# A change to a kernel

A Trainium2 kernel in raw Bass for eight cores. Each change is traced through the code before it is run; then its result is given, and at the end why.

## The inputs

From the reference program:

~~~python
kernel_name = 'mk_cond_seq_d1_seqx_r2_7b0f0c'
~~~

The reference program's inputs, by name, type and shape, before any split over the cores:

~~~text
x: float32 [2, 2048, 512]
cond_1024: float32 [2, 512]
L0_cond_ln1_w: float32 [512]
L0_cond_ln1_b: float32 [512]
L0_cond_ln2_w: float32 [512]
L0_cond_ln2_b: float32 [512]
L0_cond_ada_w: float32 [512, 3072]
L0_cond_ada_b: float32 [3072]
L0_cond_qkv_w: float32 [512, 1536]
L0_cond_qkv_b: float32 [1536]
L0_cond_proj_w: float32 [512, 512]
L0_cond_proj_b: float32 [512]
L0_cond_fc1_w: float32 [512, 2048]
L0_cond_fc1_b: float32 [2048]
L0_cond_fc2_w: float32 [2048, 512]
L0_cond_fc2_b: float32 [512]
~~~

## The kernel

This version passes the check below. Parts that the changes do not touch are left out, as marked.

~~~python
from contextlib import ExitStack
import numpy as np
import concourse.bass as bass
from concourse import mybir
F32 = mybir.dt.float32
F32R = mybir.dt.float32r
ALU = mybir.AluOpType
ACT = mybir.ActivationFunctionType
AX_X = mybir.AxisListType.X
NCORES = 8
P = 128
B, L, D = 2, 2048, 512
H, HD = 16, 32
FF = 4 * D
LN_EPS = 1e-5
KT = D // P
FT = FF // P
PER_ROW = NCORES // B
CH = L // PER_ROW
NCH = L // CH
TT = CH // P
HG = P // HD
NG = H // HG
NKT = L // P
SCALE = 1.0 / float(np.sqrt(np.float32(HD)))
NADA = 6
STACK = 3 * HD
PIECES = 3 * HG
C_COND, C_LN1W, C_LN1B, C_LN2W, C_LN2B = 0, 4, 8, 12, 16
C_ADAB = 20
C_QKVB = C_ADAB + NADA * KT
C_FC1B = C_QKVB + 3 * KT
N_COLS = C_FC1B + FT
OUT = []
# ... lines 35 to 43 left out
OUT.remove(("k", NCH - 1, 0))
OUT.insert(OUT.index(("v", NCH - 2, TT - 1)), ("k", NCH - 1, 0))
U = {item: u for u, item in enumerate(OUT)}
FIRST = [U[("k", c, 0)] for c in range(NCH)] + [len(OUT)]
KQ = [item for item in OUT if item[0] in "kq"]
NBANK = 3
NST = 4
FOUR_BANKS = 8
def slot(u):
    return u % (NBANK + 1) if u < FOUR_BANKS else u % NBANK
def turns_before(u):
    return [w for w in range(u) if slot(w) == slot(u)]
MXQ = HG * TT
MX = MXQ * NCH
AHEAD = 8
TURN_AT = NKT - 2
MX_COUNTS = (HG,) * TURN_AT + (2, AHEAD - 2)
RING = 4
LAG = 2
PAIRS, QUADS = NKT // 2, NKT // 4
LAST = NG - 1
EARLY = 4
def split_terms(a_hi, a_lo, b_hi, b_lo):
    return ((a_hi, b_hi), (a_hi, b_lo), (a_lo, b_hi))
def max_use(s, k):
    return (MX + 1) * s + k
def turn_use(s):
    return (MX + 1) * s + MX
MX_INSIDE = ((0,) * 11 + (2,), (2,) * 6 + (1, 1, 2, 1, 1, 2), (2,) * 13, (0, 0, 4, 4, 4, 4, 8))
def maxima_in_phase1(u):
    counts = [n for chunk in MX_INSIDE for n in chunk]
    at = sum(counts[:u])
    return [(m // MX, m % MX) for m in range(at, at + counts[u])]
HEADS = range(HG)
LAST_PAIRS = (0, 2, 4, 5)
LAST_PAIR_AT = {0: 4, 2: 8, 4: 12, 5: 16}
FIRST_DIRECT = 2
def paired(s, p):
    return s < LAST or p in LAST_PAIRS
def maxima_in_step(s, kt):
    if kt < TURN_AT:
        return [(s + 1, k) for k in range(AHEAD + sum(MX_COUNTS[:kt]), AHEAD + sum(MX_COUNTS[:kt + 1]))] if s + 1 < NG else []
    return [(s + 2, k) for k in range(sum(MX_COUNTS[TURN_AT:kt]), sum(MX_COUNTS[TURN_AT:kt + 1]))] if s + 2 < NG else []
def tile_at(c, pos):
    return pos - 2 if c == 0 else pos
def sum_units(s):
    return [(p, p % 2 == 1) for p in range(PAIRS)]
SUMS_AT = {p: 2 * p + 4 for p in range(PAIRS)}
DEN_AT, RECIP_AT, NORM_AT = 3, 6, 10
def pair_slot(s, p):
    return p % 4 if s < LAST else LAST_PAIRS.index(p)
def all_summed(s):
    return QUADS * (s + 1) if s < LAST else QUADS * LAST + 1
def overlay(nc, ctx, name, *layouts):
    made, size = {}, 0
    for layout in layouts:
        with ExitStack() as trial:
            for n, shape, dt in layout:
                made[n] = trial.enter_context(nc.sbuf_tensor(n, shape, dt))
        size = max(size, sum(int(np.prod(shape[1:])) for _, shape, _ in layout))
    ctx.enter_context(nc.sbuf_tensor(f"{name}_space", [P, size], F32))
    return made
def build(nc, ins, out):
    with ExitStack() as ctx:
        def sb(name, shape, dt=F32):
            return ctx.enter_context(nc.sbuf_tensor(name, shape, dt))
        def sem(name):
            return ctx.enter_context(nc.semaphore(name))
        k_dram = nc.dram_tensor("k_dram", [NG, NCH, P, 2, CH], F32)
        q_dram = nc.dram_tensor("q_dram", [NG, P, 2, CH], F32)
        rec_dram = nc.dram_tensor("rec_dram", [HG, CH], F32)
# ... lines 115 to 132 left out
        W = [P, KT, D]
# ... lines 134 to 139 left out
        r |= overlay(nc, ctx, "stack_b", [("ks1", full, F32R)],
                     [("wk_lo", W, F32R), ("wk_hi", W, F32R), ("wq_lo", W, F32R), ("wq_hi", W, F32R)],
                     [("wk_sp", [P, 2, KT, D], F32), ("ada2", W, F32), ("ada3", W, F32)],
                     [(f"w2_raw{n}", W, F32) for n in range(4)], [(f"w2_lo{n}", W, F32R) for n in range(4)])
        r |= overlay(nc, ctx, "values", [("vs", [P, NKT, D], F32)], [(f"w2_hi{n}", W, F32R) for n in range(4)])
        r |= overlay(nc, ctx, "query_stacks", [(f"qs{n}", [STACK + 1, HG, CH], F32R) for n in range(3)],
                     [("xm0", [P, D], F32), ("xm1", [P, D], F32), ("h32m0", W[:2] + [P], F32), ("h32m1", W[:2] + [P], F32),
# ... lines 147 to 167 left out
        st, part = [r[f"st{n}"] for n in range(NST)], r["part"]
        prob, pair = [r[f"prob{n}"] for n in range(RING)], [r[f"pair{n}"] for n in range(4)]
        aT, a_hi, a_lo, rec = r["aT"], r["a_hi"], r["a_lo"], r["rec"]
        wp_raw, wp_hi, wp_lo, xres, bp_bc, b2_bc = r["wp_raw"], r["wp_hi"], r["wp_lo"], r["xres"], r["bp_bc"], rec
# ... lines 172 to 176 left out
        bank = [ctx.enter_context(nc.psum_tensor(f"bank{n}", [P, CH], F32)) for n in range(8)]
# ... lines 178 to 197 left out
        w1_loaded = [sem(f"w1_loaded{n}") for n in range(4)]
        w2_loaded = [sem(f"w2_loaded{n}") for n in range(4)]
        out_stored = sem("out_stored")
        zeroed, pick_zeroed, consts_set, ident_done, ones_set = sem("zeroed"), sem("pick_zeroed"), sem("consts_set"), sem("ident_done"), sem("ones_set")
        expc_done, den_done, rden_done, silu_done, rep_done, pick_done = (sem(f"{n}_done") for n in ("expc", "den", "rden", "silu", "rep", "pick"))
        part_full, part_done, col_full, col_done = sem("part_full"), sem("part_done"), sem("col_full"), sem("col_done")
        mod_tmp, mod_done = sem("mod_tmp"), sem("mod_done")
        wk_hi_done, wk_lo_done, w_hi_done, w_lo_done = (sem(n) for n in ("wk_hi_done", "wk_lo_done", "w_hi_done", "w_lo_done"))
        b_rep_done, qkv_b_done = sem("b_rep_done"), sem("qkv_b_done")
        stats_done, mv_done, eps_done, rstd_done = sem("stats_done"), sem("mv_done"), sem("eps_done"), sem("rstd_done")
        xn_done, turned, hT_hi_done, hT_done = sem("xn_done"), sem("turned"), sem("hT_hi_done"), sem("hT_done")
        out_full, hi_done = sem("out_full"), sem("hi_done")
        out_free = [sem(f"out_free{n}") for n in range(NBANK + 1)]
        mx_full, mx_free, m16_done = sem("mx_full"), sem("mx_free"), sem("m16_done")
        s_full, exp_done, values_done, sums_done = sem("s_full"), sem("exp_done"), sem("values_done"), sem("sums_done")
        pool_pairs = sem("pool_pairs")
        o_copied, den_copied, rec_done, norm_done = sem("o_copied"), sem("den_copied"), sem("rec_done"), sem("norm_done")
        den_spread, rec_stored, rec_loaded, den_turned, rec_spread, rec_turned = sem("den_spread"), sem("rec_stored"), sem("rec_loaded"), sem("den_turned"), sem("rec_spread"), sem("rec_turned")
        wp_gated, wp_hi_done, wp_lo_done, res_biased = sem("wp_gated"), sem("wp_hi_done"), sem("wp_lo_done"), sem("res_biased")
        w1_hi_done, w1_lo_done = sem("w1_hi_done"), sem("w1_lo_done")
        w2_gated, w2_hi_done, w2_lo_done = sem("w2_gated"), sem("w2_hi_done"), sem("w2_lo_done")
        a_hi_done, a_hi_tiles, a_lo_done = sem("a_hi_done"), sem("a_hi_tiles"), sem("a_lo_done")
        proj_full, x1_done, xm_done, xm_turned, h32m_done = sem("proj_full"), sem("x1_done"), sem("xm_done"), sem("xm_turned"), sem("h32m_done")
        h2_hi_done, h2_done, f_full, g32_done, g_hi_done, g_done = (sem(n) for n in ("h2_hi_done", "h2_done", "f_full", "g32_done", "g_hi_done", "g_done"))
        fc2_done, acc_full, b2_gated, x1_biased, out_done = (sem(n) for n in ("fc2_done", "acc_full", "b2_gated", "x1_biased", "out_done"))
        def freed(u):
            return out_free[slot(u)], len(turns_before(u)) + 1
        def stored(n):
            kind, c, g = KQ[n]
            if (kind, c, g) == ("k", NCH - 1, 0):
                return k_loaded[0][c], 16 * PIECES
            return (k_stored[g], 16 * (c + 1)) if kind == "k" else (q_stored[g], 16)
        def score_bank(n):
            m = n - HG * NKT * LAST
            return ring_ps[n % NBANK] if m < 0 else (ring_ps + mx_ps)[m % (2 * NBANK)]
        def f_bank(f):
            return bank[f - 2] if 2 <= f < EARLY else f_ps[f % 2]
        def last_in_bank(f):
            return f - EARLY if f < EARLY + 2 else f - 2
        def turn_bank(n):
            return tr_first[n] if n < TT else tr_ps[n % 2]
        def pair_added(s, p, j):
            before = sum(paired(a, b) for a in range(NG) for b in range(PAIRS) if (a, b) < (s, p))
            return pool_pairs, HG * before + j + 1
        def add_pair(engine, s, p, j):
            n = PAIRS * s + pair_slot(s, p) if s == LAST else PAIRS * s + p
            if j == 0 and n >= 4:
                engine.wait_ge(sums_done, (n - 4) // 2 + 1)
            engine.wait_ge(exp_done, HG * (NKT * s + 2 * p + 1) + j + 1)
            engine.tensor_tensor(pair[pair_slot(s, p)][:, j, :], prob[2 * p % RING][:, j, :], prob[(2 * p + 1) % RING][:, j, :],
                                 ALU.add).then_inc(pool_pairs, 1)
        x_v = ins["x"].rearrange("(t p) d -> p t d", p=P)
        out_v = out.rearrange("(t p) d -> p t d", p=P)
        block = ctx.enter_context(nc.Block())
        @block.sync
        def _(sp):
            def load_x(h):
                if h >= 2:
                    sp.wait_ge(xn_done, 2 * h - 2)
                sp.dma_start(x_in[h % 2][:, :, :], x_v[:, 2 * h:2 * h + 2, :]).then_inc(x_loaded[h % 2], 16)
            def load_ada(n):
                sp.dma_start(ada[n][:, :, :], ins["ada_w"][n].rearrange("(k p) n -> p k n", p=P)).then_inc(ada_loaded[n], 16)
            def load_wk(n):
                half = slice(2 * n, 2 * n + 2)
                sp.dma_start(w_raw[0][:, half, :], ins["qkv_w"].rearrange("(k p) n -> p k n", p=P)[:, half, D:2 * D]).then_inc(wk_loaded[n], 16)
            def stage_out(n, u):
                kind, c, g = KQ[n]
                sp.wait_ge(*freed(u))
                dst = k_dram[g, c, :, :, :] if kind == "k" else q_dram[g, :, :, :]
                sp.dma_start(dst, st[n % NST][:, :, :].bitcast(F32)).then_inc(stored(n)[0], 16)
            def stack_k(n, u):
                _, c, g = KQ[n]
                sp.wait_ge(hi_done, n + 1)
                for at, half in enumerate((0, 0, 1)):
                    if half:
                        sp.wait_ge(*freed(u))
                    for j in range(HG):
                        sp.dma_start(ks[g][at * HD:(at + 1) * HD, j, c * CH:(c + 1) * CH].bitcast(F32),
                                     st[n % NST][j * HD:(j + 1) * HD, half, :].bitcast(F32)).then_inc(k_loaded[g][c], 16)
            def load_k(g, c):
                sp.wait_ge(k_stored[g], 16 * (c + 1))
                for at, half in enumerate((0, 0, 1)):
                    sp.dma_start(ks[g % 2][at * HD:(at + 1) * HD, :, c * CH:(c + 1) * CH].bitcast(F32),
                                 k_dram[g, c, :, half, :].rearrange("(j p) t -> p j t", p=HD)).then_inc(k_loaded[g][c], 16)
            def load_q(g):
                sp.wait_ge(q_stored[g], 16)
                for at, half in enumerate((0, 1, 0)):
                    sp.dma_start(qs[g % 3][at * HD:(at + 1) * HD, :, :].bitcast(F32),
                                 q_dram[g, :, half, :].rearrange("(j p) t -> p j t", p=HD)).then_inc(q_loaded[g], 16)
            def store_max(s):
                sp.wait_ge(mx_free, turn_use(s) + 1)
                sp.dma_start(qs[s % 3][STACK:STACK + 1, :, :].bitcast(F32).rearrange("o j (q p) -> o (j q) p", p=P),
                             mrow[:, :].bitcast(F32)).then_inc(m_loaded[s], 16)
            def invert(s):
                sp.wait_ge(den_copied, s + 1)
                sp.dma_start(den_flat[:, :], rec[0:P:HD, :].rearrange("j (r q) -> j r q", r=HD)).then_inc(den_spread, 16)
                sp.wait_ge(rec_done, s + 1)
                sp.dma_start(rec_dram[:, :].rearrange("j (r q) -> (j r) q", r=HD), rec_flat[:, :]).then_inc(rec_stored, 16)
                sp.wait_ge(rec_stored, 16 * (s + 1))
                sp.dma_start(rec[:, :], rec_dram[:, None, :].to_broadcast([HG, HD, CH])).then_inc(rec_loaded, 16)
# ... lines 298 to 363 left out
            def load_w1(n):
                sp.dma_start(w1_raw[n][:, :, :], ins["fc1_w"].rearrange("(k p) n -> p k n", p=P)[:, :, n * D:(n + 1) * D]).then_inc(w1_loaded[n], 16)
            def load_w2(n):
                sp.dma_start(w2_raw[n][:, :, :], ins["fc2_w"].rearrange("(f p) n -> p f n", p=P)[:, 4 * n:4 * n + 4, :]).then_inc(w2_loaded[n], 16)
# ... lines 368 to 371 left out
            sp.wait_ge(values_done, NKT * NG)
            sp.wait_ge(*pair_added(LAST, LAST_PAIRS[-1], HG - 1))
            for n in range(1, 4):
                load_w1(n)
# ... lines 376 to 382 left out
            sp.wait_ge(out_stored, 16 * TT)
        @block.gpsimd
        def _(pool):
            nc.gpsimd.memset(ident[:, :], 0.0).then_inc(zeroed, 1)
            nc.gpsimd.memset(minus_half[:, :], -0.5).then_inc(consts_set, 1)
            pool.wait_ge(zeroed, 1)
            nc.gpsimd.affine_select(out=ident[:, :], in_=ident[:, :], compare_op=ALU.not_equal, fill=1.0, base=0,
                                    pattern=[[-1, P]], channel_multiplier=1).then_inc(ident_done, 1)
            nc.gpsimd.memset(ones[:, :], 1.0).then_inc(consts_set, 1)
            def rstds(n, slot):
                pool.wait_ge(eps_done, n + 1)
                nc.gpsimd.tensor_tensor(rstd[:, slot:slot + 1], var_eps[:, slot:slot + 1], minus_half[:, :], ALU.pow).then_inc(rstd_done, 1)
            pool.wait_ge(consts_set, 1)
            for n in range(NKT):
                rstds(n, n % TT)
            for s in range(NG):
                for p in range(PAIRS):
                    if paired(s, p):
                        for j in range(HG):
                            add_pair(pool, s, p, j)
            for k in range(TT):
                rstds(NKT + k, k)
        @block.tensor
        def _(pe):
            def row_parts(dst, vec, mat, sem_):
                for k in range(KT):
                    last = nc.tensor.matmul(dst[k * HD:(k + 1) * HD, :], vec[:, k, :], mat[:, k, :], start=True, stop=True)
                last.then_inc(sem_, 1)
            def partials(dst, n, sem_):
                pe.wait_ge(ada_loaded[n], 16)
                row_parts(dst, silu_rep, ada[n], sem_)
            def columns(dst, n, sem_):
                for m in range(KT):
                    last = nc.tensor.matmul(dst[:, m:m + 1], part[:, n % 2, m * P:(m + 1) * P], pick4[:, 0:1], start=True, stop=True)
                last.then_inc(sem_, 1)
            def transposes(n):
                pe.wait_ge(xn_done, n + 1)
                if n >= TT:
                    pe.wait_ge(hT_done, n - 1)
                for j in range(KT):
                    last = nc.tensor.transpose(turn_bank(n)[:, j, :], xn[n % 2][:, j * P:(j + 1) * P], ident[:, :])
                last.then_inc(turned, 1)
            def maximum(s, k):
# ... lines 426 to 428 left out
                if j == 0 and q == 0:
                    pe.wait_ge(k_loaded[s][c], 16 * PIECES if (s, c) == (0, NCH - 1) else 48)
                n = max_use(s, k)
                if n >= NBANK:
                    pe.wait_ge(mx_free, n - NBANK + 1)
                elif n == 1:
                    pe.wait_ge(qkv_b_done, 3)
                elif n == 2:
                    pe.wait_ge(*freed(FOUR_BANKS - 1))
                nc.tensor.matmul(mx_ps[n % NBANK][:, :], qs[s % 3][0:STACK, j, q * P:(q + 1) * P],
                                 ks[s % 2][0:STACK, j, c * CH:(c + 1) * CH], start=True, stop=True).then_inc(mx_full, 1)
            def turn_max(s):
                n = turn_use(s)
                pe.wait_ge(m16_done, s + 1)
                pe.wait_ge(mx_free, n - NBANK + 1)
                nc.tensor.transpose(mx_ps[n % NBANK][0:MXQ, 0:P], m16[:, :], ident[:, :]).then_inc(mx_full, 1)
            def output(u, halfway=None):
# ... lines 446 to 449 left out
                if kind == "part":
                    if i > 2:
                        pe.wait_ge(out_full, u)
                    partials(dst, i, out_full)
                elif kind == "sum":
                    pe.wait_ge(*freed(U[("part", c, i)]))
                    if i in (2, 5):
# ... lines 457 to 459 left out
                else:
                    if u == FIRST[c]:
                        pe.wait_ge(hT_done, TT * (c + 1))
                    if c == 0 and (kind, i) in (("q", 0), ("v", 0)):
                        pe.wait_ge(w_lo_done, "kqv".index(kind))
                    w = "kqv".index(kind)
                    inner = maxima_in_phase1(u)
# ... lines 467 to 491 left out
            def early_ada(at, n):
                if at >= 1:
                    pe.wait_ge(part_done, at)
                partials(mx_ps[0], n, part_full)
            def early_bias(at, n):
                pe.wait_ge(part_done, at)
                pe.wait_ge(b_rep_done, 1)
                if n >= 1:
                    pe.wait_ge(w_loaded[n], 16)
                row_parts(mx_ps[0], mod_b_rep, w_raw[n], part_full)
            def early_columns(at):
                pe.wait_ge(part_done, at + 1)
                if at in (1, 2):
                    pe.wait_ge(col_done, at)
                elif at >= 3:
                    pe.wait_ge(qkv_b_done, at - 2)
                columns(mx_ps[1], at, col_full)
            def keep_busy(count):
                for _ in range(count):
                    nc.tensor.matmul(ring_ps[0][:, 0:P], ident[:, :], ident[:, :], start=True, stop=True)
# ... lines 512 to 525 left out
            def first_terms(u, k):
                f = slice(u * P, (u + 1) * P)
                for n, (lhs, rhs) in enumerate(split_terms(w_hi[0][:, k, f], w_lo[0][:, k, f], hT_hi[0][:, k, :], hT_lo[0][:, k, :])):
                    last = nc.tensor.matmul(ring_ps[u][:, :], lhs, rhs, start=(k == 0 and n == 0), stop=(k == KT - 1 and n == 2))
                if k == KT - 1:
                    last.then_inc(out_full, 1)
# ... lines 532 to 541 left out
            for u, (kind, c, i) in enumerate(OUT):
                if u >= 2:
                    output(u, halfway=(lambda u=u: early_columns(u)) if u <= 4 else None)
                if u in (2, 3):
                    early_bias(u + 1, u - 1)
# ... lines 547 to 550 left out
            def score(s, kt, j):
                n = HG * (NKT * s + kt) + j
                m = n - HG * NKT * LAST
                if m >= 2 * NBANK:
                    pe.wait_ge(exp_done, n - 2 * NBANK + 1)
                elif m >= NBANK:
                    pe.wait_ge(mx_free, turn_use(LAST) + 1)
                elif n < NBANK:
                    for u in range(len(OUT) - NBANK, len(OUT)):
                        if u % NBANK == n:
                            pe.wait_ge(*freed(u))
                else:
                    pe.wait_ge(exp_done, n - NBANK + 1)
                nc.tensor.matmul(score_bank(n)[:, :], ks[s % 2][:, j, kt * P:(kt + 1) * P], qs[s % 3][:, j, :],
                                 start=True, stop=True).then_inc(s_full, 1)
            def values(s, kt):
                if kt == 0 and s >= 1:
                    pe.wait_ge(o_copied, s)
                pe.wait_ge(exp_done, HG * (NKT * s + kt + 1))
                for j in range(HG):
                    f = slice(s * P + j * HD, s * P + (j + 1) * HD)
                    last = nc.tensor.matmul(o_ps[j * HD:(j + 1) * HD, :], vs[:, kt, f], prob[kt % RING][:, j, :],
                                            start=(kt == 0), stop=(kt == NKT - 1))
                last.then_inc(values_done, 1)
            def key_sums(s, p, ends):
                if p == 0 and s >= 1:
                    pe.wait_ge(den_copied, s)
                pe.wait_ge(*pair_added(s, p, HG - 1))
                for j in range(HG):
                    last = nc.tensor.matmul(den_ps[j * HD:(j + 1) * HD, :], ones[:, :], pair[pair_slot(s, p)][:, j, :],
                                            start=(s < LAST and p == 0), stop=(s < LAST and (p, ends) == sum_units(s)[-1]))
                if ends:
                    last.then_inc(sums_done, 1)
            def direct_sums(kt):
                if kt == FIRST_DIRECT:
                    pe.wait_ge(den_copied, LAST)
                for j in range(HG):
                    last = nc.tensor.matmul(den_ps[j * HD:(j + 1) * HD, :], ones[:, :], prob[kt % RING][:, j, :],
                                            start=(kt == FIRST_DIRECT), stop=(kt == NKT - 1))
                if kt == NKT - 1:
                    last.then_inc(sums_done, 1)
            def values_last(kt):
                pe.wait_ge(exp_done, HG * (NKT * LAST + kt + 1))
                if not paired(LAST, kt // 2):
                    direct_sums(kt)
                values(LAST, kt)
            def narrow(s, kt):
                if kt < LAG and s >= 1:
                    values(s - 1, NKT - 2)
                    values(s - 1, NKT - 1)
                for n in (kt - 2, kt - 1):
                    if n >= 0 and s == LAST:
                        values_last(n)
                    elif n >= 0:
                        values(s, n)
                for p in range(PAIRS):
                    if s < LAST and SUMS_AT[p] == kt:
                        key_sums(s, p, p % 2 == 1)
                    if s >= 1 and SUMS_AT[p] == NKT + kt:
                        key_sums(s - 1, p, p % 2 == 1)
                    if s == LAST and p in LAST_PAIRS and LAST_PAIR_AT[p] == kt:
                        key_sums(s, p, False)
            def proj(k, g):
                tok = slice(k * P, (k + 1) * P)
                for n, (lhs, rhs) in enumerate(split_terms(a_hi[:, g, tok], a_lo[:, g, tok], wp_hi[:, g, :], wp_lo[:, g, :])):
                    last = nc.tensor.matmul(proj_ps[k][:, :], lhs, rhs, start=(g == 0 and n == 0), stop=(g == LAST and n == 2))
                return last
            for s in range(NG):
                pe.wait_ge(m_loaded[s], 16)
                if s == 1:
                    pe.wait_ge(ones_copied, 16)
                if s == 0:
                    pe.wait_ge(ones_set, 32)
                    pe.wait_ge(consts_set, 2)
                for kt in range(NKT):
                    todo = maxima_in_step(s, kt)
                    turning = s + 1 < NG and kt == TURN_AT
                    for j in range(HG):
                        part_j = todo[len(todo) * j // HG:len(todo) * (j + 1) // HG] if not turning else todo if j == HG - 1 else []
                        behind = turning or kt % 2 == 0 and j in (1, 2)
                        if not behind:
# ... lines 632 to 643 left out
            def turn_den():
                pe.wait_ge(den_copied, NG)
                for q in range(TT):
                    last = nc.tensor.transpose(den_turn[:, q, :], rec[:, q * P:(q + 1) * P], ident[:, :])
                last.then_inc(den_turned, 1)
            def turn_rec():
                pe.wait_ge(rec_spread, 1)
                for q in range(TT):
                    last = nc.tensor.transpose(rec_ps[:, q * P:(q + 1) * P], rec[:, q * P:(q + 1) * P], ident[:, :])
                last.then_inc(rec_turned, 1)
            def proj_last(k):
                pe.wait_ge(a_lo_done, LAST + k + 1)
                proj(k, LAST).then_inc(proj_full, 1)
            def turn_m(k):
                pe.wait_ge(xm_done, k + 1)
                if k == 0:
                    pe.wait_ge(o_copied, NG)
                if k >= 2:
                    pe.wait_ge(h32m_done, k - 1)
                for j in range(KT):
                    last = nc.tensor.transpose(tr_ps[k % 2][:, j, :], xm[k % 2][:, j * P:(j + 1) * P], ident[:, :])
                last.then_inc(xm_turned, 1)
            values_last(NKT - 2)
            key_sums(LAST, LAST_PAIRS[-1], False)
            values_last(NKT - 1)
            def fc1(f, half=None):
                if half is None:
                    if f % 4 == 0:
                        pe.wait_ge(w1_lo_done, f // 4 + 1)
                    pe.wait_ge(g32_done, last_in_bank(f) + 1)
                    tok = slice(0, CH)
                else:
                    tok = slice(half * CH // 2, (half + 1) * CH // 2)
                n, at = f // 4, slice(f % 4 * P, (f % 4 + 1) * P)
                for k in range(KT):
                    for m, (lhs, rhs) in enumerate(split_terms(w1_hi[n][:, k, at], w1_lo[n][:, k, at], h2_hi[:, k, tok], h2_lo[:, k, tok])):
                        last = nc.tensor.matmul(f_bank(f)[:, tok], lhs, rhs, start=(k == 0 and m == 0), stop=(k == KT - 1 and m == 2))
                if half != 0:
                    last.then_inc(f_full, 1)
# ... lines 683 to 697 left out
            def early_fc1(f):
                if f == 0:
                    pe.wait_ge(w1_lo_done, 1)
                    pe.wait_ge(norm_done, LAST + TT)
                    pe.wait_ge(h2_done, 2)
                if f >= 2:
                    pe.wait_ge(x1_done, f - 1)
                fc1(f, 0)
# ... lines 706 to 740 left out
        def _(act):
            def upper_h(n):
                c, tok = n // TT, slice(n % TT * P, (n % TT + 1) * P)
                act.wait_ge(turned, n + 1)
                if n % TT == 0 and c >= 1:
                    act.wait_ge(out_full, max(FIRST[c - 1], 1))
                nc.scalar.activation(hT_hi[c % 2][:, :, tok], turn_bank(n)[:, :, :], ACT.Copy).then_inc(hT_hi_done, 1)
            def copy_part(at):
                act.wait_ge(part_full, at + 1)
                if at >= 2:
                    act.wait_ge(col_full, at - 1)
                nc.scalar.activation(part[:, at % 2, :], mx_ps[0][:, :], ACT.Copy).then_inc(part_done, 1)
            act.wait_ge(cols_loaded, 16)
            nc.scalar.activation(expc[:, :], cols[:, C_COND:C_COND + KT], ACT.Exp, scale=-1.0).then_inc(expc_done, 1)
            def upper(n):
                act.wait_ge(w_loaded[n], 16)
                act.wait_ge(mod_done, 1)
                for k in range(KT):
                    nc.scalar.activation(w_hi[n][:, k, :], w_raw[n][:, k, :], ACT.Identity, scale=mod_w[:, 0, k:k + 1]).then_inc(w_hi_done, 1)
            def upper_k():
                act.wait_ge(mod_done, 1)
                for k in range(KT):
                    act.wait_ge(wk_loaded[k // 2], 16)
                    nc.scalar.activation(w_hi[0][:, k, :], w_raw[0][:, k, :], ACT.Identity, scale=mod_w[:, 0, k:k + 1]).then_inc(wk_hi_done, 1)
# ... lines 765 to 773 left out
            for u, (kind, c, i) in enumerate(OUT):
                src = out_ps[slot(u)]
                if kind in "kq":
                    n = KQ.index((kind, c, i))
                    act.wait_ge(out_full, u + 1)
                    if n >= NST:
                        act.wait_ge(*stored(n - NST))
                    act.wait_ge(qkv_b_done, 1 if kind == "k" else 2)
                    at = (KT if kind == "k" else 0) + i
                    nc.scalar.activation(st[n % NST][:, 0, :], src[:, :], ACT.Identity, bias=qkv_b[:, at:at + 1]).then_inc(hi_done, 1)
# ... lines 784 to 798 left out
            def exponential(s, kt, j):
                n = NKT * s + kt
                act.wait_ge(s_full, HG * n + j + 1)
                if n >= RING:
                    act.wait_ge(values_done, n - RING + 1)
                    if paired((n - RING) // NKT, (n - RING) % NKT // 2):
                        act.wait_ge(*pair_added((n - RING) // NKT, (n - RING) % NKT // 2, j))
                nc.scalar.activation(prob[kt % RING][:, j, :], score_bank(HG * n + j)[:, :], ACT.Exp, scale=SCALE).then_inc(exp_done, 1)
            def copy_outputs(s):
                act.wait_ge(values_done, NKT * (s + 1))
                nc.scalar.activation(aT[:, s, :], o_ps[:, :], ACT.Copy).then_inc(o_copied, 1)
            def upper1(n):
                act.wait_ge(w1_loaded[n], 16)
                if n == 1:
                    act.wait_ge(sums_done, all_summed(LAST))
                nc.scalar.activation(w1_hi[n][:, :, :], w1_raw[n][:, :, :], ACT.Copy).then_inc(w1_hi_done, 1)
            def copy_denominators(s):
                act.wait_ge(sums_done, all_summed(s))
                if s >= 1:
                    act.wait_ge(norm_done, s)
                nc.scalar.activation(rec[:, :], den_ps[:, :], ACT.Copy).then_inc(den_copied, 1)
# ... lines 820 to 829 left out
            def upper_a(k):
                act.wait_ge(norm_done, LAST + k + 1)
                act.wait_ge(qkv_b_done, 3)
                tok, at = slice(k * P, (k + 1) * P), 2 * KT + LAST
                nc.scalar.activation(a_hi[:, LAST, tok], aT[:, LAST, tok], ACT.Identity, bias=qkv_b[:, at:at + 1]).then_inc(a_hi_tiles, 1)
            def upper2(n):
                act.wait_ge(w2_gated, n + 1)
                if n == 0:
                    act.wait_ge(values_done, NKT * NG)
                nc.scalar.activation(w2_hi[n][:, :, :], w2_raw[n][:, :, :], ACT.Copy).then_inc(w2_hi_done, 1)
            def upper_m(k):
                act.wait_ge(xm_turned, k + 1)
                if k >= 2:
                    act.wait_ge(h2_done, k - 1)
                for j in range(KT):
                    last = nc.scalar.activation(h32m[k % 2][:, j, :], tr_ps[k % 2][:, j, :], ACT.Identity,
                                                bias=mod_b[:, 1, j:j + 1], scale=mod_w[:, 1, j:j + 1])
                last.then_inc(h32m_done, 1)
                act.wait_ge(h32m_done, k + 1)
                nc.scalar.activation(h2_hi[:, :, k * P:(k + 1) * P], h32m[k % 2][:, :, :], ACT.Copy).then_inc(h2_hi_done, 1)
# ... lines 850 to 868 left out
        def _(dve):
            def tile_stats(n, x, slot):
                nc.vector.bn_stats(stats[:, slot, :], x).then_inc(stats_done, 1)
                dve.wait_ge(stats_done, n + 1)
                nc.vector.tensor_copy(scrap[:, 0:2], cols[:, 0:2])
                nc.vector.bn_aggr(mv[:, slot, :], stats[:, slot, :]).then_inc(mv_done, 1)
                dve.wait_ge(mv_done, n + 1)
                nc.vector.tensor_scalar(var_eps[:, slot:slot + 1], mv[:, slot, 1:2], LN_EPS, None, ALU.add).then_inc(eps_done, 1)
            def x_stats(n):
                dve.wait_ge(x_loaded[n // 2 % 2], 16 * (n // 4 + 1))
                tile_stats(n, x_in[n // 2 % 2][:, n % 2, :], n % TT)
            def normalise(n):
                dve.wait_ge(rstd_done, n + 1)
                if n >= 2:
                    dve.wait_ge(turned, n - 1)
                slot = n % TT
                nc.vector.tensor_scalar(xn[n % 2][:, :], x_in[n // 2 % 2][:, n % 2, :], mv[:, slot, 0:1], rstd[:, slot:slot + 1],
                                        ALU.subtract, ALU.mult).then_inc(xn_done, 1)
            def lower_h(n):
                c, tok = n // TT, slice(n % TT * P, (n % TT + 1) * P)
                dve.wait_ge(hT_hi_done, n + 1)
                nc.vector.tensor_tensor(hT_lo[c % 2][:, :, tok], turn_bank(n)[:, :, :], hT_hi[c % 2][:, :, tok].bitcast(F32),
                                        ALU.subtract).then_inc(hT_done, 1)
            def lower(n):
                if n == 2:
                    dve.wait_ge(part_full, 5)
                for k in range(KT):
                    dve.wait_ge(w_hi_done, KT * (n - 1) + k + 1)
                    last = nc.vector.scalar_tensor_tensor(w_lo[n][:, k, :], w_raw[n][:, k, :], mod_w[:, 0, k:k + 1], w_hi[n][:, k, :].bitcast(F32),
                                                          ALU.mult, ALU.subtract)
                last.then_inc(w_lo_done, 1)
            def lower_k(k):
                dve.wait_ge(wk_hi_done, k + 1)
                nc.vector.scalar_tensor_tensor(w_lo[0][:, k, :], w_raw[0][:, k, :], mod_w[:, 0, k:k + 1], w_hi[0][:, k, :].bitcast(F32),
                                               ALU.mult, ALU.subtract).then_inc(wk_lo_done, 1)
            def modulation_scale(n):
                lw = (C_LN1W, C_LN2W)[n]
                nc.vector.scalar_tensor_tensor(mod_w[:, n, :], mod[:, 2 * n + 1, :], 1.0, cols[:, lw:lw + KT], ALU.add, ALU.mult).then_inc(mod_done, 1)
            def modulation_shift(n):
                lb = (C_LN1B, C_LN2B)[n]
                nc.vector.scalar_tensor_tensor(mod_t[:, n, :], mod[:, 2 * n + 1, :], 1.0, cols[:, lb:lb + KT], ALU.add, ALU.mult).then_inc(mod_tmp, 1)
                dve.wait_ge(mod_tmp, n + 1)
                nc.vector.tensor_tensor(mod_b[:, n, :], mod_t[:, n, :], mod[:, 2 * n, :], ALU.add).then_inc(mod_done, 1)
            def maximum(s, k):
                n = max_use(s, k)
                c, jq = k // MXQ, k % MXQ
                dve.wait_ge(mx_full, n + 1)
                nc.vector.tensor_reduce(mpart[:, jq, c:c + 1], mx_ps[n % NBANK][:, :], AX_X, ALU.max).then_inc(mx_free, 1)
            def combine(s):
                dve.wait_ge(mx_free, max_use(s, MX - 1) + 1)
                nc.vector.tensor_reduce(m16[:, :], mpart[:, :, :], AX_X, ALU.max).then_inc(m16_done, 1)
            def negate(s):
                n = turn_use(s)
                dve.wait_ge(mx_full, n + 1)
                if s >= 1:
                    dve.wait_ge(m_loaded[s - 1], 16)
                nc.vector.tensor_scalar(mrow[:, :], mx_ps[n % NBANK][0:MXQ, 0:P], -1.0, None, ALU.mult).then_inc(mx_free, 1)
# ... lines 926 to 930 left out
            dve.wait_ge(expc_done, 1)
            nc.vector.tensor_scalar(den[:, :], expc[:, :], 1.0, None, ALU.add).then_inc(den_done, 1)
            dve.wait_ge(den_done, 1)
            nc.vector.reciprocal(rden[:, :], den[:, :]).then_inc(rden_done, 1)
# ... lines 935 to 939 left out
            def modulation_column(at, n):
                dve.wait_ge(col_full, at + 1)
                nc.vector.tensor_tensor(mod[:, n, :], mx_ps[1][:, 0:KT], cols[:, C_ADAB + n * KT:C_ADAB + (n + 1) * KT], ALU.add).then_inc(col_done, 1)
                dve.wait_ge(col_done, at + 1)
            def bias_column(at, n):
                dve.wait_ge(col_full, at + 1)
                nc.vector.tensor_tensor(qkv_b[:, n * KT:(n + 1) * KT], mx_ps[1][:, 0:KT], cols[:, C_QKVB + n * KT:C_QKVB + (n + 1) * KT], ALU.add).then_inc(qkv_b_done, 1)
            x_stats(0)
            x_stats(1)
# ... lines 949 to 969 left out
            for u, (kind, c, i) in enumerate(OUT):
# ... lines 971 to 982 left out
                if kind in "kq":
# ... lines 984 to 986 left out
                    nc.vector.scalar_tensor_tensor(st[n % NST][:, 1, :], src[:, :], qkv_b[:, col:col + 1], st[n % NST][:, 0, :].bitcast(F32),
                                                   ALU.add, ALU.subtract).then_inc(out_free[b], 1)
                elif kind == "sum":
                    dve.wait_ge(out_full, u + 1)
                    if i in (2, 5):
                        dve.wait_ge(bc_loaded, 32)
                        nc.vector.tensor_tensor(gates[:, i // 3, :], src[:, :], gates[:, i // 3, :], ALU.add).then_inc(out_free[b], 1)
                    else:
                        nc.vector.tensor_tensor(mod[:, i - 1, :], src[:, 0:KT], cols[:, C_ADAB + i * KT:C_ADAB + (i + 1) * KT], ALU.add).then_inc(out_free[b], 1)
                    if i == 4:
                        dve.wait_ge(*freed(u))
# ... lines 998 to 1007 left out
            def reciprocals(s):
                dve.wait_ge(den_spread, 16 * (s + 1))
                nc.vector.reciprocal(rec_flat[:, :], den_flat[:, :]).then_inc(rec_done, 1)
            def late_work():
                def gate_wp():
                    dve.wait_ge(wp_loaded, 16)
                    nc.vector.tensor_tensor(wp_raw[:, :, :], wp_raw[:, :, :], gates[:, 0:1, :].to_broadcast([P, KT, D]), ALU.mult).then_inc(wp_gated, 1)
                def gate_bias():
                    dve.wait_ge(tail_loaded, 32)
                    nc.vector.tensor_tensor(bp_bc[:, :], bp_bc[:, :], gates[:, 0, :], ALU.mult).then_inc(res_biased, 1)
                def add_bias():
                    dve.wait_ge(res_biased, 1)
                    nc.vector.tensor_tensor(xres[:, :, :], xres[:, :, :], bp_bc[:, :].rearrange("p (o d) -> p o d", o=1).to_broadcast([P, TT, D]), ALU.add).then_inc(res_biased, 1)
                def wp_upper():
                    dve.wait_ge(wp_gated, 1)
                    nc.vector.tensor_copy(wp_hi[:, :, :], wp_raw[:, :, :]).then_inc(wp_hi_done, 1)
                def wp_lower():
                    dve.wait_ge(wp_hi_done, 1)
                    nc.vector.tensor_tensor(wp_lo[:, :, :], wp_raw[:, :, :], wp_hi[:, :, :].bitcast(F32), ALU.subtract).then_inc(wp_lo_done, 1)
                def w1_upper():
                    dve.wait_ge(w1_loaded[0], 16)
                    nc.vector.tensor_copy(w1_hi[0][:, :, :], w1_raw[0][:, :, :]).then_inc(w1_hi_done, 1)
                def w1_lower():
                    dve.wait_ge(w1_hi_done, 1)
                    nc.vector.tensor_tensor(w1_lo[0][:, :, :], w1_raw[0][:, :, :], w1_hi[0][:, :, :].bitcast(F32), ALU.subtract).then_inc(w1_lo_done, 1)
                def split_a(g):
                    at = 2 * KT + g
                    dve.wait_ge(norm_done, g + 1)
                    dve.wait_ge(res_biased, 2)
                    dve.wait_ge(qkv_b_done, 3)
                    nc.vector.tensor_scalar(a_hi[:, g, :], aT[:, g, :], qkv_b[:, at:at + 1], None, ALU.add).then_inc(a_hi_done, 1)
                    dve.wait_ge(a_hi_done, g + 1)
                    nc.vector.scalar_tensor_tensor(a_lo[:, g, :], aT[:, g, :], qkv_b[:, at:at + 1], a_hi[:, g, :].bitcast(F32),
                                                   ALU.add, ALU.subtract).then_inc(a_lo_done, 1)
                return {4: [gate_wp, wp_upper, wp_lower], 5: [gate_bias, add_bias], 6: [w1_upper], 9: [w1_lower, lambda: split_a(0)],
                        14: [lambda: split_a(1)], 15: [lambda: split_a(2)]}
# ... lines 1044 to 1061 left out
            def normalise_a(k):
                tok = slice(k * P, (k + 1) * P)
                nc.vector.tensor_tensor(aT[:, LAST, tok], aT[:, LAST, tok], rec_ps[:, tok], ALU.mult).then_inc(norm_done, 1)
            def lower_a(k):
                tok, at = slice(k * P, (k + 1) * P), 2 * KT + LAST
                dve.wait_ge(a_hi_tiles, k + 1)
                nc.vector.scalar_tensor_tensor(a_lo[:, LAST, tok], aT[:, LAST, tok], qkv_b[:, at:at + 1], a_hi[:, LAST, tok].bitcast(F32),
                                               ALU.add, ALU.subtract).then_inc(a_lo_done, 1)
            def residual(k):
                dve.wait_ge(proj_full, k + 1)
                dve.wait_ge(res_biased, 2)
                nc.vector.tensor_tensor(xres[:, k, :], proj_ps[k][:, :], xres[:, k, :], ALU.add).then_inc(x1_done, 1)
                dve.wait_ge(x1_done, k + 1)
                tile_stats(NKT + k, xres[:, k, :], k)
            def normalise_m(k):
                dve.wait_ge(rstd_done, NKT + k + 1)
                if k >= 2:
                    dve.wait_ge(xm_turned, k - 1)
                nc.vector.tensor_scalar(xm[k % 2][:, :], xres[:, k, :], mv[:, k, 0:1], rstd[:, k:k + 1], ALU.subtract, ALU.mult).then_inc(xm_done, 1)
            def split_m(k):
                tok = slice(k * P, (k + 1) * P)
                dve.wait_ge(h2_hi_done, k + 1)
                nc.vector.tensor_tensor(h2_lo[:, :, tok], h32m[k % 2][:, :, :], h2_hi[:, :, tok].bitcast(F32), ALU.subtract).then_inc(h2_done, 1)
# ... lines 1085 to 1092 left out
            def lower2(n):
                dve.wait_ge(w2_hi_done, n + 1)
                nc.vector.tensor_tensor(w2_lo[n][:, :, :], w2_raw[n][:, :, :], w2_hi[n][:, :, :].bitcast(F32), ALU.subtract).then_inc(w2_lo_done, 1)
            def lower1(n):
                dve.wait_ge(w1_hi_done, n + 1)
                nc.vector.tensor_tensor(w1_lo[n][:, :, :], w1_raw[n][:, :, :], w1_hi[n][:, :, :].bitcast(F32), ALU.subtract).then_inc(w1_lo_done, 1)
            def quarter1(k):
                dve.wait_ge(w1_hi_done, 2)
                done = nc.vector.tensor_tensor(w1_lo[1][:, k, :], w1_raw[1][:, k, :], w1_hi[1][:, k, :].bitcast(F32), ALU.subtract)
                if k == KT - 1:
                    done.then_inc(w1_lo_done, 1)
            def gate_w2(n):
                dve.wait_ge(w2_loaded[n], 16)
                nc.vector.tensor_tensor(w2_raw[n][:, :, :], w2_raw[n][:, :, :], gates[:, 1:2, :].to_broadcast([P, 4, D]), ALU.mult).then_inc(w2_gated, 1)
            def gate_b2():
                dve.wait_ge(b2_loaded, 16)
                nc.vector.tensor_tensor(b2_bc[:, :], b2_bc[:, :], gates[:, 1, :], ALU.mult).then_inc(b2_gated, 1)
            def add_b2(k):
                dve.wait_ge(b2_gated, 1)
                dve.wait_ge(xm_done, k + 1)
                nc.vector.tensor_tensor(xres[:, k, :], xres[:, k, :], b2_bc[:, :], ALU.add).then_inc(x1_biased, 1)
            for k in range(TT):
                normalise_a(k)
# ... lines 1116 to 1150 left out
            for k in range(TT):
                dve.wait_ge(acc_full, k + 1)
                dve.wait_ge(x1_biased, k + 1)
                nc.vector.tensor_tensor(xres[:, k, :], acc_ps[k][:, :], xres[:, k, :], ALU.add).then_inc(out_done, 1)
_COLUMNS = ("ln1_w", "ln1_b", "ln2_w", "ln2_b", "ada_b", "qkv_b", "fc1_b")
_WHOLE = ("qkv_w", "ada_b", "proj_w", "proj_b", "fc1_w", "fc2_w", "fc2_b")
def build_program(nc, shapes):
    ins = {name: nc.dram_tensor(f"in_{name}", shape, F32, kind="ExternalInput").ap() for name, shape in shapes.items()}
    out = nc.dram_tensor("out_0", (CH, D), F32, kind="ExternalOutput").ap()
    build(nc, ins, out)
# ... lines 1161 to 1182 left out
~~~

## The check

Each version is built for the chip and then run in the instruction-level simulator with its race detector on. The run must end, and the outputs must be finite and agree with the reference within bounds. A version can fail by a data race, a semaphore race, a deadlock, NaN or inf, wrong values, a read of memory that it has not written, or a refusal by the build. The simulator fills memory that was never written with NaN and refuses most reads of bytes that still belong to an earlier tile.

## Change 1, to the kernel above

~~~diff
--- before.py
+++ after.py
@@ -76,7 +76,7 @@
     return [(m // MX, m % MX) for m in range(at, at + counts[u])]
 HEADS = range(HG)
 LAST_PAIRS = (0, 2, 4, 5)
-LAST_PAIR_AT = {0: 4, 2: 8, 4: 12, 5: 16}
+LAST_PAIR_AT = {2: 10, 4: 12, 5: 16}
 FIRST_DIRECT = 2
 def paired(s, p):
     return s < LAST or p in LAST_PAIRS
@@ -86,14 +86,15 @@
     return [(s + 2, k) for k in range(sum(MX_COUNTS[TURN_AT:kt]), sum(MX_COUNTS[TURN_AT:kt + 1]))] if s + 2 < NG else []
 def tile_at(c, pos):
     return pos - 2 if c == 0 else pos
-def sum_units(s):
-    return [(p, p % 2 == 1) for p in range(PAIRS)]
-SUMS_AT = {p: 2 * p + 4 for p in range(PAIRS)}
+ADDED_TO = {0: 1, 2: 3, 4: 5}
+LAST_ADDED_TO = {0: 2}
+SUMS_AT = {1: 10, 3: 14, 6: 16, 5: 18, 7: 18}
+SUMMED = list(SUMS_AT)
 DEN_AT, RECIP_AT, NORM_AT = 3, 6, 10
 def pair_slot(s, p):
     return p % 4 if s < LAST else LAST_PAIRS.index(p)
 def all_summed(s):
-    return QUADS * (s + 1) if s < LAST else QUADS * LAST + 1
+    return len(SUMMED) * (s + 1) if s < LAST else len(SUMMED) * LAST + 1
 def overlay(nc, ctx, name, *layouts):
     made, size = {}, 0
     for layout in layouts:
@@ -210,7 +211,7 @@
         out_free = [sem(f"out_free{n}") for n in range(NBANK + 1)]
         mx_full, mx_free, m16_done = sem("mx_full"), sem("mx_free"), sem("m16_done")
         s_full, exp_done, values_done, sums_done = sem("s_full"), sem("exp_done"), sem("values_done"), sem("sums_done")
-        pool_pairs = sem("pool_pairs")
+        pool_pairs, pairs_joined = sem("pool_pairs"), [sem(f"pairs_joined{n}") for n in range(len(ADDED_TO))]
         o_copied, den_copied, rec_done, norm_done = sem("o_copied"), sem("den_copied"), sem("rec_done"), sem("norm_done")
         den_spread, rec_stored, rec_loaded, den_turned, rec_spread, rec_turned = sem("den_spread"), sem("rec_stored"), sem("rec_loaded"), sem("den_turned"), sem("rec_spread"), sem("rec_turned")
         wp_gated, wp_hi_done, wp_lo_done, res_biased = sem("wp_gated"), sem("wp_hi_done"), sem("wp_lo_done"), sem("res_biased")
@@ -239,10 +240,17 @@
         def pair_added(s, p, j):
             before = sum(paired(a, b) for a in range(NG) for b in range(PAIRS) if (a, b) < (s, p))
             return pool_pairs, HG * before + j + 1
+        def joined(s, p):
+            into = list(ADDED_TO.values()) if s < LAST else list(LAST_ADDED_TO.values())
+            return pairs_joined[into.index(p)], 16 * (s + 1)
         def add_pair(engine, s, p, j):
-            n = PAIRS * s + pair_slot(s, p) if s == LAST else PAIRS * s + p
-            if j == 0 and n >= 4:
-                engine.wait_ge(sums_done, (n - 4) // 2 + 1)
+            if j == 0:
+                n = pair_slot(s, p) if s == LAST else p
+                before = (s, n - 4) if n >= 4 else (s - 1, n + 4)
+                if before[0] >= 0 and before[1] in ADDED_TO:
+                    engine.wait_ge(*joined(before[0], ADDED_TO[before[1]]))
+                elif before[0] >= 0:
+                    engine.wait_ge(sums_done, len(SUMMED) * before[0] + SUMMED.index(before[1]) + 1)
             engine.wait_ge(exp_done, HG * (NKT * s + 2 * p + 1) + j + 1)
             engine.tensor_tensor(pair[pair_slot(s, p)][:, j, :], prob[2 * p % RING][:, j, :], prob[(2 * p + 1) % RING][:, j, :],
                                  ALU.add).then_inc(pool_pairs, 1)
@@ -400,6 +408,10 @@
                     if paired(s, p):
                         for j in range(HG):
                             add_pair(pool, s, p, j)
+                        for a, b in (ADDED_TO if s < LAST else LAST_ADDED_TO).items():
+                            if b == p:
+                                pool.wait_ge(*pair_added(s, p, HG - 1))
+                                nc.gpsimd.dma_start(pair[pair_slot(s, b)][:, :, :], pair[pair_slot(s, a)][:, :, :], accum_op=ALU.add).then_inc(joined(s, b)[0], 16)
             for k in range(TT):
                 rstds(NKT + k, k)
         @block.tensor
@@ -572,14 +584,17 @@
                     last = nc.tensor.matmul(o_ps[j * HD:(j + 1) * HD, :], vs[:, kt, f], prob[kt % RING][:, j, :],
                                             start=(kt == 0), stop=(kt == NKT - 1))
                 last.then_inc(values_done, 1)
-            def key_sums(s, p, ends):
-                if p == 0 and s >= 1:
+            def key_sums(s, p):
+                if s < LAST and p == SUMMED[0] and s >= 1:
                     pe.wait_ge(den_copied, s)
-                pe.wait_ge(*pair_added(s, p, HG - 1))
+                if p in (ADDED_TO if s < LAST else LAST_ADDED_TO).values():
+                    pe.wait_ge(*joined(s, p))
+                else:
+                    pe.wait_ge(*pair_added(s, p, HG - 1))
                 for j in range(HG):
                     last = nc.tensor.matmul(den_ps[j * HD:(j + 1) * HD, :], ones[:, :], pair[pair_slot(s, p)][:, j, :],
-                                            start=(s < LAST and p == 0), stop=(s < LAST and (p, ends) == sum_units(s)[-1]))
-                if ends:
+                                            start=(s < LAST and p == SUMMED[0]), stop=(s < LAST and p == SUMMED[-1]))
+                if s < LAST:
                     last.then_inc(sums_done, 1)
             def direct_sums(kt):
                 if kt == FIRST_DIRECT:
@@ -603,13 +618,14 @@
                         values_last(n)
                     elif n >= 0:
                         values(s, n)
-                for p in range(PAIRS):
+                for p in SUMMED:
                     if s < LAST and SUMS_AT[p] == kt:
-                        key_sums(s, p, p % 2 == 1)
+                        key_sums(s, p)
                     if s >= 1 and SUMS_AT[p] == NKT + kt:
-                        key_sums(s - 1, p, p % 2 == 1)
-                    if s == LAST and p in LAST_PAIRS and LAST_PAIR_AT[p] == kt:
-                        key_sums(s, p, False)
+                        key_sums(s - 1, p)
+                for p in LAST_PAIR_AT:
+                    if s == LAST and LAST_PAIR_AT[p] == kt:
+                        key_sums(s, p)
             def proj(k, g):
                 tok = slice(k * P, (k + 1) * P)
                 for n, (lhs, rhs) in enumerate(split_terms(a_hi[:, g, tok], a_lo[:, g, tok], wp_hi[:, g, :], wp_lo[:, g, :])):
@@ -664,7 +680,7 @@
                     last = nc.tensor.transpose(tr_ps[k % 2][:, j, :], xm[k % 2][:, j * P:(j + 1) * P], ident[:, :])
                 last.then_inc(xm_turned, 1)
             values_last(NKT - 2)
-            key_sums(LAST, LAST_PAIRS[-1], False)
+            key_sums(LAST, LAST_PAIRS[-1])
             values_last(NKT - 1)
             def fc1(f, half=None):
                 if half is None:
~~~

### Trace

1. The diff in order.
- `LAST_PAIR_AT` loses pair 0 and moves pair 2 from step 8 to 10.
- `sum_units` goes. `ADDED_TO`, `LAST_ADDED_TO`, a new `SUMS_AT` and `SUMMED` = [1, 3, 6, 5, 7] come in, and `all_summed` uses `len(SUMMED)` = 5.
- Three semaphores `pairs_joined` are added.
- `joined` is new, and `add_pair` has new reuse waits on the four `pair` slots.
- Pool gains an accumulating DMA between `pair` slots.
- `key_sums` changes its wait, its start and stop flags and its increments on `den_ps`.
- `narrow` and the tail follow the new signature.

2. Is every pair counted once? For s = 0..2, slots are p % 4. Pair 0 goes from slot 0 into slot 1 (pair 1), pair 2 from slot 2 into slot 3 (pair 3), and pair 4 from slot 0 into slot 1 (pair 5). PE then sums 1, 3, 6, 5, 7, which covers all eight pairs once. For s = 3, the slots are 0→0, 2→1, 4→2, 5→3. Pair 0 is added into pair 2, and PE sums 2, 4 and, in the tail, 5. Pairs 1, 3, 6 and 7 go through `direct_sums` at kt 2, 3, 6, 7, 12..15. Nothing is missing or doubled.

3. Do the matmul flags match the issue order? `SUMS_AT` puts 1 at kt 10, 3 at kt 14, 6 at kt 0 of the next group, and 5 then 7 at kt 2. All are even steps, and the old table also used steps 10, 14, 16 and 18, so `narrow` reaches them. The first is p = 1 with `start=True`, the last p = 7 with `stop=True`. The four j write separate 32-partition quadrants, so one start does not clear another's bits. In group 3, `direct_sums(2)` has start and is issued from `narrow(3, 4)`. Pair 2 at 10, pair 4 at 12 and the tail's pair 5 follow without start, and kt 15 has stop. The moved first unit therefore does not overwrite a partial sum.

4. Do the `sums_done` counts agree? Each `key_sums` with s < 3 increments once: 5, 10, 15 after the groups. Group 3 increments only at `direct_sums(15)`, giving 16. `all_summed` gives 5, 10, 15 and 5*3 + 1 = 16. `copy_denominators(s)` thus waits for exactly the last unit. The next write of `den_ps`, at kt 10 of s ≥ 1, has `pe.wait_ge(den_copied, s)`, and group 3 has the wait with `LAST` in `direct_sums`. The bank is ordered both ways.

5. Is the DMA's data ready? After the four adds of pair b, Pool executes `pool.wait_ge(*pair_added(s, p, HG - 1))`. For s = 0, p = 1 that is 4*1 + 4 = 8; for s = 1, p = 3, 4*11 + 4 = 48; for s = 3, p = 2, `before` is 24 + 1 = 25, giving 104. The count includes every earlier pair, so both source and destination are complete. The wait matters, because Pool issue order alone would not give it. PE reads b after `pe.wait_ge(*joined(s, p))`, the full 16 of that DMA.

6. Could the slots be overwritten too early? For s < 3:
- p = 0 has before (s-1, 4), waiting `joined(s-1, 5)`: the DMA that read slot 0.
- p = 1 has (s-1, 5), waiting `sums_done` 5(s-1) + 4, since index of 5 is 3.
- p = 2 has (s-1, 6), waiting 5(s-1) + 3; p = 3 has (s-1, 7), waiting 5(s-1) + 5.
- p = 4 waits `joined(s, 1)`, p = 5 waits 5s + 1, p = 6 waits `joined(s, 3)`, p = 7 waits 5s + 2.

For s = 3, slot numbers 0, 1, 2, 3 give before pairs 4, 5, 6, 7 of group 2: `joined(2, 5)`, then 14, 13, 15. Each names the last reader of its slot. For s = 0 with n < 4, `before[0]` is -1 and there is no earlier user.

7. Are the DMA semaphores clean? `pairs_joined[0]` reaches 16, 32, 48 for pair 1, then 64 for pair 2 of group 3, since `into` is [2] and its index is 0. Could two increments of one semaphore overlap? Pool itself waits for `joined(s, 1)` before pair 4, `joined(s, 3)` before pair 6, and `joined(s, 5)` before pair 0 of the next group. So each DMA on one semaphore has landed before the next is issued. The mixed-completion hazard that the Trainium skill's DMA page describes for two DMAs on one semaphore does not arise.

8. Can the later sums make a cycle?
- Pair 5 waits for PE's sum of pair 1 at kt 10. At `narrow(s, 10)`, PE needs exps through 9 and the DMA after pair 1. Exps 8 and 9 need pair 2, which needs the sum of (s-1, 6), issued at kt 0. None needs pair 5; the first exp needing it is 14.
- Pair 7 waits for the sum of pair 3 at kt 14, which needs `joined(s, 3)` and exps through 13; exps 12 and 13 need pair 4. For its slot, pair 4 needs only `joined(s, 1)`. The first exp needing pair 7 is (s+1, 2).
- At (s+1, 2), PE waits for `joined(s, 5)` and pair 7, that is exp (s, 15), which needs pair 5. All precede. Pair 1 of s+1 then waits for the sum of pair 5 issued there, and is first needed by exp 6.
- `DEN_AT` = 3 on ACT waits for the units at kt 2, which need nothing from exps at step 3 or later: score (s+1, 2, 3) waits for exp (s+1, 2, 0). The calling lines are partly left out; pair 7 already stood at 18.
- Group 3: pair 2 waits for 14, pair 4 for 13, pair 5 for 15, all met at kt 2. PE wants pair 2 at 10, pair 4 at 12 and pair 5 in the tail, after exp 11. No cycle.

9. Is the DMA legal? Accumulate belongs to GpSimd's queue by the Trainium skill's page "DMA: Bandwidth & Descriptors", and this is issued there. Both sides are SBUF, [128, 4, 512], disjoint slots of the same type, with partition in dim 0 and each element named once. One row is 4*512 = 2048 elements, equal to the CCE limit of 2048 on that page. The declaration of `pair` is left out; if it is F32R, the destination casts, and that too is allowed from GpSimd. The same page warns of accumulates beside another access of the same bytes; steps 5 and 6 close both sides. Whether the builder takes accumulate with that dtype is not shown.

10. Does the later overlay still wait for the slots? `upper1(1)` waits `sums_done` 16, which PE raises after waiting on `joined(3, 2)` and reading pairs 2, 4 and 5. The DMA's read of slot 0 is therefore over as well. `load_w1` for n 1..3 still waits on `values_done` and the last Pool add, which cover `prob`; the DMA never touches `prob`. The overlay layouts are left out. The three extra semaphores are a small growth; the total cannot be formed.

11. Weighing: counts, flags, slots and waits all agree. The riskiest new access is the accumulate into `pair` slot 1, closed by `pool.wait_ge(*pair_added(s, p, HG - 1))` before it and `pe.wait_ge(*joined(s, p))` after it. What remains is the unseen dtype of `pair` and its treatment in an accumulating DMA. The forecast is a pass.

Verdict before the run: it passes the check (chance of passing: 80 in 100).

### Result

The version passed the check. It also gave the right result on a Trainium2 chip.

## Why change 1 passed

A near version failed with a semaphore race:

~~~text
SemaphoreRace: Pool (I-355) waits for semaphore $204 pairs_joined >= 16, which can be met by Pool (I-335) (incremented it to 16) and also by Pool (I-353) (incremented it to 32): on hardware the wait may pass after either.
~~~

From that version to this one:

~~~diff
--- before.py
+++ after.py
@@ -212,5 +212,5 @@
         mx_full, mx_free, m16_done = sem("mx_full"), sem("mx_free"), sem("m16_done")
         s_full, exp_done, values_done, sums_done = sem("s_full"), sem("exp_done"), sem("values_done"), sem("sums_done")
-        pool_pairs, pairs_joined = sem("pool_pairs"), sem("pairs_joined")
+        pool_pairs, pairs_joined = sem("pool_pairs"), [sem(f"pairs_joined{n}") for n in range(len(ADDED_TO))]
         o_copied, den_copied, rec_done, norm_done = sem("o_copied"), sem("den_copied"), sem("rec_done"), sem("norm_done")
         den_spread, rec_stored, rec_loaded, den_turned, rec_spread, rec_turned = sem("den_spread"), sem("rec_stored"), sem("rec_loaded"), sem("den_turned"), sem("rec_spread"), sem("rec_turned")
@@ -243,5 +243,5 @@
         def joined(s, p):
             into = list(ADDED_TO.values()) if s < LAST else list(LAST_ADDED_TO.values())
-            return pairs_joined, 16 * (len(ADDED_TO) * s + into.index(p) + 1)
+            return pairs_joined[into.index(p)], 16 * (s + 1)
         def add_pair(engine, s, p, j):
             if j == 0:
@@ -412,5 +412,5 @@
                             if b == p:
                                 pool.wait_ge(*pair_added(s, p, HG - 1))
-                                nc.gpsimd.dma_start(pair[pair_slot(s, b)][:, :, :], pair[pair_slot(s, a)][:, :, :], accum_op=ALU.add).then_inc(pairs_joined, 16)
+                                nc.gpsimd.dma_start(pair[pair_slot(s, b)][:, :, :], pair[pair_slot(s, a)][:, :, :], accum_op=ALU.add).then_inc(joined(s, b)[0], 16)
             for k in range(TT):
                 rstds(NKT + k, k)
~~~

The easiest place to break is Pool's slot-reuse wait before pair 4, `engine.wait_ge(*joined(before[0], ADDED_TO[before[1]]))`. When it is reached, the accumulate into pair 1 may still be in flight, and Pool has already issued the one into pair 3. In the near version both raised one `pairs_joined`, in group 0 to 16 and to 32. The message shows the wait for 16 (I-355) being met by I-335 or by I-353. In the near version's `joined` only s = 0, p = 1 gives 16, and Pool waits for that only before pair 4 of group 0.

The deciding rule is in the message: either increment can meet the wait. The Trainium skill's page "DMA: Bandwidth & Descriptors" gives the chip's side. Engines finish independently, so two DMAs in flight need a semaphore each when a wait counts only one of them.

Here `return pairs_joined[into.index(p)], 16 * (s + 1)` gives each destination its own count, and the DMA increments `joined(s, b)[0]`. Reuse is serial: Pool waits for `joined(s, 1)` before pair 4, `joined(s, 3)` before pair 6 and `joined(s, 5)` before pair 0 of the next group. Index 0 thus goes 16, 32, 48, then 64 for pair 2 of group 3, each landed before the next is issued. Data order is closed by `pool.wait_ge(*pair_added(s, p, HG - 1))` and PE's `pe.wait_ge(*joined(s, p))`.

The trace in hindsight. The forecast was right. Step 7 decided it: it asked whether two increments of one semaphore could overlap and closed this with Pool's waits between uses, the very hazard of the near version. Steps 5 and 6 closed the data and slot orders. Recounted: 8, 48 and 104 in step 5; 14, 13 and 15 in step 6; 5, 10, 15 and 16 in step 4. One detail of step 8 is too wide: score (s+1, 2, 3) waits for exp (s+1, 2, 0) only for s+1 < 3. In group 3 `score` uses six banks there and waits for exp (3, 1, 1), which is earlier, so the conclusion stands.

Step 9 took the shape of `pair` from left-out lines and left its dtype open; the pass and the chip run settle that the accumulating DMA is accepted and gives the right result. Step 8 leaned on left-out calls of `narrow` and of the copy at `DEN_AT`; the completed runs settle that doubt.

To carry over. When a change adds DMAs that one queue can have in flight together, check that each wait's count can be met only by the DMAs it counts: where another in flight could meet it, give each in-flight slot its own semaphore, and find the wait that separates two uses of the same one.
